# Neighbour-list building for the sparse layer: row numbers folded into the rank, list scatters split over two DRAM buffers per half, and a new schedule for scatter, fetch and turn

A Trainium2 kernel in Tile, reviewed for correctness before it was run.

## The reference

~~~python
import numpy as np
import jax
import jax.numpy as jnp
def _softmax(x, axis=-1):
    return jax.nn.softmax(x, axis=axis)
def _gelu(x):
    return jax.nn.gelu(x, approximate=True)
def _silu(x):
    return jax.nn.silu(x)
def _sigmoid(x):
    return jax.nn.sigmoid(x)
def _layernorm(x, axis=-1, eps=1e-5):
    m = jnp.mean(x, axis=axis, keepdims=True)
    v = jnp.var(x, axis=axis, keepdims=True)
    return (x - m) / jnp.sqrt(v + eps)
def _scatter_add(tgt, idx, src, axis=0):
    return tgt.at[idx].add(src)
def _segment_sum(src, seg, n):
    return jax.ops.segment_sum(src, seg, n)
kernel_name = 'mk_adj_preln_d2_adj_512_f6270d'
def setup_inputs(seed: int = 0):
    np.random.seed(seed)
    _w = jnp.asarray
    def _rec_inputs():
        import jax
        import jax.numpy as jnp
        _gk = jax.random.key(seed)
        x = -0.0002928 + 1 * jax.random.normal(jax.random.fold_in(_gk, 1), (4096, 512), jnp.float32)
        _a = jax.random.bernoulli(jax.random.fold_in(_gk, 2), 0.00390625, (4096, 4096))
        _a = jnp.logical_or(_a, jnp.swapaxes(_a, -1, -2))
        _a = jnp.logical_or(_a, jnp.eye(4096, dtype=bool))
        _af = _a.astype(jnp.float32)
        _af = _af * jax.random.uniform(jax.random.fold_in(_gk, 3), (4096, 4096), jnp.float32, 0.05, 1)
        adj = _af
        return x, adj
    x, adj = _rec_inputs()
    def _L0_gnn_setup():
        import jax, jax.numpy as jnp
        import numpy as np
        N = 8192
        DIN = 512
        DOUT = 512
        key = jax.random.key(seed)
        k1, k2, k3 = jax.random.split(key, 3)
        x = jax.random.normal(k1, (N, DIN), dtype=jnp.float32)
        adj = jax.random.uniform(k2, (N, N), dtype=jnp.float32)
        W = jax.random.normal(k3, (DIN, DOUT), dtype=jnp.float32) * (1.0 / np.sqrt(DIN))
        b = jnp.zeros((DOUT,), dtype=jnp.float32)
        return {'x': x, 'adj': adj, 'W': W, 'b': b}
    _L0_gnn_all = _L0_gnn_setup()
    _L0_gnn_in = {k: v for k, v in _L0_gnn_all.items() if k in ('W', 'b', )}
    del _L0_gnn_all
    def _L1_gnn_setup():
        import jax, jax.numpy as jnp
        import numpy as np
        ALPHA = 0.2
        NEG_INF = -1000000000000.0
        key = jax.random.key(seed)
        k1, k2, k3, k4, k5 = jax.random.split(key, 5)
        N, F = (4096, 512)
        inp = jax.random.normal(k1, (N, F), dtype=jnp.float32)
        adj = jax.random.randint(k2, (N, N), 0, 2).astype(jnp.float32)
        W = jax.random.normal(k3, (F, F), dtype=jnp.float32) * (1.414 / np.sqrt(F))
        a = jax.random.normal(k4, (2 * F, 1), dtype=jnp.float32) * 0.05
        wtrans = jax.random.normal(k5, (2 * F, F), dtype=jnp.float32) * (1.414 / np.sqrt(1.5 * F))
        return {'inp': inp, 'adj': adj, 'W': W, 'a': a, 'wtrans': wtrans}
    _L1_gnn_all = _L1_gnn_setup()
    _L1_gnn_in = {k: v for k, v in _L1_gnn_all.items() if k in ('W', 'a', 'wtrans', )}
    del _L1_gnn_all
    return {
        "x": x,
        "adj": adj,
        "L0_gnn_W": _L0_gnn_in["W"],
        "L0_gnn_b": _L0_gnn_in["b"],
        "L1_gnn_W": _L1_gnn_in["W"],
        "L1_gnn_a": _L1_gnn_in["a"],
        "L1_gnn_wtrans": _L1_gnn_in["wtrans"],
    }
def reference(x, adj, L0_gnn_W, L0_gnn_b, L1_gnn_W, L1_gnn_a, L1_gnn_wtrans):
    import jax
    import jax.numpy as jnp
    def _L0_gnn_ref(x, adj, W, b):
        import jax, jax.numpy as jnp
        import numpy as np
        N = 8192
        DIN = 512
        DOUT = 512
        rowsum = adj.sum(axis=1)
        d_inv_sqrt = jnp.where(rowsum > 0, rowsum ** (-0.5), 0.0)
        normalized_adj = d_inv_sqrt[:, None] * adj * d_inv_sqrt[None, :]
        support = normalized_adj @ x
        out = support @ W + b
        return jax.nn.relu(out)
    def _L1_gnn_ref(inp, adj, W, a, wtrans):
        import jax, jax.numpy as jnp
        import numpy as np
        ALPHA = 0.2
        NEG_INF = -1000000000000.0
        F_out = W.shape[1]
        h = inp @ W
        Wh1 = h @ a[:F_out, :]
        Wh2 = h @ a[F_out:, :]
        e = jax.nn.leaky_relu(Wh1 + Wh2.T, ALPHA)
        mask = adj > 0
        attention = jax.nn.softmax(jnp.where(mask, e, NEG_INF), axis=1)
        negative_attention = -jax.nn.softmax(jnp.where(mask, -e, NEG_INF), axis=1)
        h_prime = attention @ inp
        h_prime_negative = negative_attention @ inp
        h_prime_double = jnp.concatenate([h_prime, h_prime_negative], axis=1)
        new_h_prime = h_prime_double @ wtrans
        return jax.nn.elu(new_h_prime)
    h = jnp.maximum(_layernorm(x, axis=-1), 0.0)
    x = x + _L0_gnn_ref(h, adj, L0_gnn_W, L0_gnn_b)
    h = jnp.maximum(_layernorm(x, axis=-1), 0.0)
    x = x + _L1_gnn_ref(h, adj, L1_gnn_W, L1_gnn_a, L1_gnn_wtrans)
    return x
~~~

## The kernel before

This version passed the check below.

Parts that the change does not touch are left out, as marked.

~~~python
from contextlib import ExitStack
from functools import partial
import concourse.bass as bass
import concourse.tile as tile
from concourse import bass_isa, mybir
from concourse._compat import with_exitstack
F32 = mybir.dt.float32
U8 = mybir.dt.uint8
U16 = mybir.dt.uint16
I32 = mybir.dt.int32
BF16 = mybir.dt.bfloat16
AF = mybir.ActivationFunctionType
ALU = mybir.AluOpType
AX = mybir.AxisListType
PSUM = bass.MemoryType.PSUM
DRAM = bass.MemoryType.DRAM
P = 128
IB = 512
GROUPS = ((28, 4), (16, 4), (20, 4), (0, 4), (4, 4), (8, 4), (12, 4), (26, 2), (24, 2))
PAIR0 = 16
PAIR1 = 20
AHEAD = 4
Y_PARTS = (9, 10, 13)
T_PARTS = (7, 9)
EPS = 1e-5
ALPHA = 0.2
NEG = -1e12
RB = 64
SB = 32
NE = 8
CODES = (2, 6, 4, 36, 38, 34, 35, 16, 24, 8)
SORTED = tuple(sorted(CODES))
CAPS = (88, 40, 88, 64, 32, 48, 40, 88, 40, 88)
SHARES = (0.104, 0.0297, 0.104, 0.068, 0.0193, 0.0382, 0.0297, 0.104, 0.0297, 0.104)
NTAB = 8
LISTED = (8, 6, 7)
CHUNKS = (8, 7, 7)
ENDS = (5, 3)
BOTH = (10, 12, 13)
HALVES = (
# ... lines 41 to 43 left out
ROW_T = 512
ROW_W = 516
ROW = 644
MAXS = 40.0
TINY = 2.0**-110
def dense_layer1(
    tc, adj_t, wtrans, out, x1_dram, table, s_all, t_all, ident, ones, load_adj_t, bank
):
    nc = tc.nc
    N, F = out.shape
    NJ, NB, NT, FC = N // P, N // IB, IB // P, F // P
    NP = NJ // 2
    QJ, QR = NJ // NE, N // NE + 1
    nm = {}
    run_max = {}
    with tc.tile_pool(name="inp", bufs=1) as inp_pool, tc.tile_pool(
        name="nm_even", bufs=1
    ) as nm_even, tc.tile_pool(name="nm_odd", bufs=1) as nm_odd, tc.tile_pool(
        name="ain1", bufs=2
    ) as ain, tc.tile_pool(name="mrow", bufs=1) as mrow, tc.tile_pool(
        name="q", bufs=2
    ) as qpool, tc.tile_pool(name="wt", bufs=1) as wt_pool, tc.tile_pool(
        name="rows", bufs=1
    ) as rows, tc.tile_pool(name="tmp", bufs=1) as tmp, tc.tile_pool(
        name="p", bufs=3
    ) as p_pool, tc.tile_pool(name="u", bufs=1) as u_pool, tc.tile_pool(
        name="work1", bufs=1
    ) as work, tc.tile_pool(name="small1", bufs=2) as small:
        nt_all = small.tile([P, NJ], F32, tag="nt_all", name="nt_all", bufs=1)
        nc.vector.tensor_scalar(nt_all, t_all, -1.0, None, ALU.mult)
        t02_all = small.tile([P, NJ], F32, tag="t02_all", name="t02_all", bufs=1)
        nc.vector.tensor_scalar(t02_all, t_all, ALPHA, None, ALU.mult)
        inp = []
        for j in range(NJ):
            h = inp_pool.tile([P, F], F32, tag=f"inp{j}", name=f"inp{j}")
# ... lines 79 to 81 left out
        def make_mask(pool, b, jp, at):
            m = pool.tile([P, 2, IB], U8, tag=f"nm{jp}", name=f"nm{b}_{jp}")
            nc.vector.tensor_scalar(m, at, 0.0, None, ALU.is_le)
            nm[b, jp] = m
        def fold_max(b, j):
            m = nm[b, j // 2][:, j % 2, :]
            if j == 0:
                run_max[b] = [
                    mrow.tile([P, IB], F32, tag=f"run{g}", name=f"run{g}_{b}") for g in range(2)
                ]
            for g, bias in enumerate((t_all, nt_all)):
                r = run_max[b][g]
                q = r if j == 0 else qpool.tile([P, IB], F32, tag="q", name=f"q{b}_{j}_{g}")
# ... lines 95 to 97 left out
        wt_sb = wt_pool.tile([P, 2 * FC, F], F32, name="wt_sb")
# ... lines 99 to 105 left out
        def make_rows(b):
            def tile_of(pool, tag):
                return pool.tile([P, IB], F32, tag=tag, name=f"{tag}_{b}")
            s_ps = bank(f"s_ps{b}")
            for it in range(NT):
                k = b * NT + it
                s_bc = small.tile([P, P], F32, tag="s_bc", name=f"s_bc{k}")
# ... lines 113 to 138 left out
        def weights_tile(b, g, j):
            a_row, b_row = row[b][g]
            p = p_pool.tile([P, IB], F32, tag="p", name=f"p{b}_{g}_{j}")
# ... lines 142 to 156 left out
        def inverse_sums(b, g, total):
# ... lines 158 to 166 left out
            rl = small.tile([P, NT], F32, tag=f"rl{g}", name=f"rl{b}_{g}")
# ... lines 168 to 171 left out
        def finish1(b, u, rl0, total1):
            rl = (rl0, inverse_sums(b, 1, total1))
            for it in range(NT):
                j = b * NT + it
                x1 = work.tile([P, F], F32, tag="x1", name=f"x1_{j}")
# ... lines 177 to 187 left out
                y = work.tile([P, F], F32, tag="y", name=f"y1_{j}", bufs=1)
# ... lines 189 to 192 left out
                e = work.tile([P, F], F32, tag="e", name=f"e{j}")
# ... lines 194 to 202 left out
        for b in range(NB):
            u, total, rl0 = {}, {}, None
            for g in range(2):
                acc = [bank(f"u{b}_{g}_{c}") for c in range(FC)]
                total[g] = small.tile([P, IB], F32, tag=f"tot{g}", name=f"tot{b}_{g}", bufs=1)
# ... lines 208 to 231 left out
                u[g] = u_pool.tile([P, FC, IB], F32, tag=f"u{g}", name=f"u_sb{b}_{g}")
# ... lines 233 to 252 left out
):
    nc = tc.nc
    N, F = x.shape
    NJ = N // P
    NP = NJ // 2
    FC = F // P
    RC = N // 4
    NR = N // RB
    NH = NR // 4
    EN = N // NE
    EJ = NJ // NE
    ER = EN + 1
    NC = sum(LISTED)
    FIRST = LISTED[0] * P
    MID = (LISTED[0] + LISTED[1]) * P
    LEN = NC * P
    STR = LEN + 3 * P
    TURN = 3
    TROWS = NH * STR // P // TURN
    RPT = NR // NTAB
    TT = RPT * RB // P
    late0, n_late = GROUPS[-1]
    tab0, tab1 = PAIR0 // TT, PAIR1 // TT
    NK = len(CAPS)
    OUTER, INNER = ENDS[0] * P, ENDS[1] * P
    sbuf = partial(tc.tile_pool, reuse_waits="tile")
    const = ctx.enter_context(sbuf(name="const", bufs=1))
    ps = ctx.enter_context(tc.tile_pool(name="ps", bufs=8, space=PSUM))
    dram = ctx.enter_context(tc.tile_pool(name="dram", bufs=1, space=DRAM))
    def bank(name):
        return ps.tile([P, 512], F32, tag="ps", name=name)
    ones = const.tile([P, P], F32, name="ones")
    nc.vector.memset(ones, 1.0)
    ident = const.tile([P, P], F32, name="ident")
    with sbuf(name="init", bufs=1) as init:
        column = init.tile([P, P], F32, name="column")
# ... lines 289 to 296 left out
    d_all = const.tile([P, NJ], F32, name="d_all")
    s_all = const.tile([P, NJ], F32, name="s_all")
    t_all = const.tile([P, NJ], F32, name="t_all")
    base = const.tile([P, 1], F32, name="base")
    nc.vector.tensor_copy(base, line[:, 0:1])
    eighth = const.tile([P, 1], F32, name="eighth")
    def make_base():
        nc.vector.memset(eighth, 0.0)
        for e in range(1, NE):
            step = const.tile([P, 1], F32, tag="step", name=f"step{e}")
            nc.vector.tensor_scalar(step, base, e * NH - 0.5, None, ALU.is_gt)
            nc.vector.tensor_tensor(eighth, eighth, step, ALU.add)
        nc.vector.tensor_scalar(base, eighth, float(ER), float(EN), ALU.mult, ALU.add)
    sign = const.tile([P, 1], F32, name="sign")
    for k in range(P // SB):
        nc.gpsimd.memset(sign[k * SB : (k + 1) * SB, :], (1.0, -1.0)[k % 2])
    idx = [const.tile([P, NH, STR // P], I32, name=f"idx{g}") for g in range(2)]
    count = const.tile([P, 2, NK], F32, name="count")
    bounds = const.tile([P, NK], F32, name="bounds")
    for k, c in enumerate(SORTED):
        nc.gpsimd.memset(bounds[:, k : k + 1], 0.5 - c)
    listed = const.tile([P, 2, NK], F32, name="listed")
    room = [const.tile([NH, 1], F32, name=f"room{g}") for g in range(2)]
    x1_dram = [dram.tile([P, F], F32, tag=f"x1d{j}", name=f"x1d{j}") for j in range(NJ)]
    table = [
        dram.tile([NE * ER, ROW], I32, tag=f"table{g}", name=f"table{g}") for g in range(NTAB)
    ]
    s_dram = dram.tile([N], F32, tag="sd", name="sd")
    wa_dram = dram.tile([2, F], F32, tag="wad", name="wad")
    lst_dram = [dram.tile([NH * STR, 1], F32, tag=f"ld{g}", name=f"ld{g}") for g in range(2)]
    def rows_of(g, e):
        return table[g][e * ER : e * ER + EN, :].rearrange("(k p) c -> p k c", p=P)
    def load_adj_t(pool, b, jp):
        at = pool.tile([P, 2, IB], F32, tag="ain", name=f"at{b}_{jp}")
        nc.sync.dma_start(
            out=at,
            in_=adj_t[jp * 2 * P : (jp + 1) * 2 * P, b * IB : (b + 1) * IB].rearrange(
# ... lines 334 to 336 left out
        return at
    steps = [(c, r) for c in range(NK) for r in range(CAPS[c] // 8)]
    def place(c, n, side):
        p = SHARES[c]
        return (n + side * 6 * (n * (1 - p)) ** 0.5) / p
    def window(n):
        c, r = steps[n]
        lo = max(8 * r, int(place(c, 8 * r, -1)) // 8 * 8) if r else 0
        return min(lo, EN - 64), min(EN, int(place(c, 8 * r + 8, 1)) // 8 * 8 + 8 + P)
    def list_round(g, n):
        c, r = steps[n]
        if r == 0:
            keys[g] = make_pool.tile([P, EN], F32, tag="key", name=f"key{g}_{c}")
            lst[g] = make_pool.tile([P, max(CAPS)], F32, tag="lst", name=f"lst{g}_{c}", bufs=6)
            nc.vector.scalar_tensor_tensor(
                keys[g], codes[g], float(CODES[c]), rank, ALU.is_equal, ALU.mult
            )
        lo, hi = window(n)
        key, top = keys[g][:, lo:hi], lst[g][:, 8 * r : 8 * r + 8]
        nc.vector.max(top, key)
        if r + 1 < CAPS[c] // 8:
            nc.vector.match_replace(key, top, key, 0.0)
    def count_listed(g, c, lst):
        one = make_pool.tile([P, EN], F32, tag="flag16", name=f"listed{g}_{c}")[:, : CAPS[c]]
        k = SORTED.index(CODES[c])
        nc.scalar.activation(
            one, lst[:, : CAPS[c]], AF.Sign, accum_out=listed[:, g, k : k + 1]
        )
    def table_rows(g, c, lst):
        li = lst[:, : CAPS[c]]
        nc.scalar.activation(li, li, AF.Identity, bias=base, scale=-1.0)
        return li
    def join(g, li, n):
        c, e = n // NE, n % NE
        return nc.gpsimd.indirect_dma_start(
            out=lst_dram[g][:, :],
            out_offset=bass.IndirectOffsetOnAxis(ap=off[g][:, e, c : c + 1], axis=0),
            in_=li[e * NH : (e + 1) * NH, :],
            in_offset=None,
        )
    def fetch_lists(g, pool, queue):
        rows = pool.tile([TROWS, TURN * P], F32, tag="deal", name=f"deal{g}", bufs=1)
        queue.dma_start(
            out=rows.rearrange("r (c p) -> r c p", p=P),
            in_=lst_dram[g].rearrange("(c r p) o -> r c (p o)", c=TURN, p=P),
        )
        return rows
    def turn_lists(g, rows, pin):
        turned = bank(f"deal_ps{g}")
        for c in range(TURN):
            i = nc.tensor.transpose(
                turned[:, c * TROWS : (c + 1) * TROWS],
                rows[:, c * P : (c + 1) * P],
                ident[:TROWS, :TROWS],
            )
            if pin:
                tc.keep_in_program_order(i)
        return turned
    def keep_lists(g, turned):
        nc.vector.tensor_copy(idx[g].rearrange("p b k -> p (b k)"), turned[:, : NH * STR // P])
    def mean_var(pool, xt, name, pin):
        st = pool.tile([P, 6], F32, tag="st", name=f"st{name}")
# ... lines 399 to 401 left out
        mv = pool.tile([P, 2], F32, tag="mv", name=f"mv{name}")
# ... lines 403 to 405 left out
    later_tables = [*range(tab1 + 1, NTAB), *range(tab0)]
    def put_row(queue, g, j, h):
        return queue.dma_start(
            out=rows_of(g, j // EJ)[:, j % EJ, :ROW_W], in_=h.bitcast(I32)
        )
    def copy_rows(queue, g, j, n):
        r = j // EJ * ER + j % EJ * P
        return queue.dma_start(
            out=table[g][r : r + n * P, :ROW_W], in_=table[tab0][r : r + n * P, :ROW_W]
        )
    def gather(gt, n, a, pin=False):
        c = sum(LISTED[:a])
        for k in range(LISTED[a]):
# ... lines 419 to 433 left out
    def scores(s, z, t):
# ... lines 435 to 437 left out
        )
    def exps(z, p, bound=False, pin=False, leaky=True):
        if leaky:
            nc.vector.scalar_tensor_tensor(z, z, ALPHA, z, ALU.mult, ALU.max)
# ... lines 442 to 448 left out
    def mask_out(r, p, mask):
        m = mask[:, :, r % RPT * RB : (r % RPT + 1) * RB]
        m = m.rearrange("p k (h i) -> p k h i", h=2)
        for g in range(2):
            e = p[:, :, :, g]
            nc.vector.scalar_tensor_tensor(e, m, 0.0, e, ALU.is_gt, ALU.mult)
    def half_products(r, u, p, row, chunks, end=True, pin=False, begin=True):
        for ks in zip(*chunks):
            for h, k in enumerate(ks):
# ... lines 458 to 466 left out
    def tree(pool, r, q, half, tag="tree", bufs=3):
        t = pool.tile([P, half, 2 * RB], F32, tag=tag, name=f"tree{r}", bufs=1)
# ... lines 469 to 473 left out
        total = pool.tile([P, 2 * RB], F32, tag="total", name=f"total{r}", bufs=bufs)
# ... lines 475 to 480 left out
    def invert_sums(pool, r, cs, pin=False):
        rl = pool.tile([P, 1], F32, tag="rl", name=f"rl{r}")
# ... lines 483 to 487 left out
    def turn_u(r, u, ut, pin=False):
        tp = ps.tile([P, FC, 2, 2, SB], F32, tag="ps", name=f"tp{r}")
# ... lines 490 to 499 left out
    late_m = late_mask.tile([P, EJ, TT * P], U8, name="late_m")
    with sbuf(name="y0", bufs=1) as y_pool, sbuf(name="wa", bufs=1) as wa_pool, sbuf(name="bits", bufs=4) as bits_pool, sbuf(name="small0", bufs=4) as small, ExitStack() as rest, ExitStack() as lists:
        list_pool = lists.enter_context(sbuf(name="list", bufs=1, side="right"))
        tally = [list_pool.tile([P, EN], I32, name=f"tally{g}") for g in range(2)]
        def list_tables(pool):
            rank = pool.tile([P, EN], F32, name="rank")
# ... lines 506 to 512 left out
            before = pool.tile([P, NE + 1, NH], F32, name="before")
            start = pool.tile([NH, 1], F32, name="start")
# ... lines 515 to 523 left out
        off = [list_pool.tile([NH, NE, NK], I32, name=f"off{g}") for g in range(2)]
        others_of = [list_pool.tile([P, EJ], F32, name=f"others{g}") for g in range(2)]
# ... lines 526 to 532 left out
        def fill_before():
            nc.vector.memset(before[:, 0, :], 0.0)
            for e in range(NE):
                nc.vector.tensor_tensor(
                    before[:, e + 1, :], before[:, e, :], ident[:, e * NH : (e + 1) * NH], ALU.add
                )
        codes, keys, lst = {}, {}, {}
        b_bc = wa_pool.tile([P, F], F32, name="b_bc")
        wa_bc = [wa_pool.tile([P, F], F32, tag=f"wa{g}", name=f"wa{g}") for g in range(2)]
        y_tiles = {}
        for k in (2, 1, 0):
            y_tiles[k] = y_pool.tile([P, Y_PARTS[k] * F], F32, tag=f"y{k}", name=f"y{k}")
# ... lines 545 to 547 left out
        def block_codes(g, b):
            if b == 0:
                codes[g] = code = make_pool.tile(
                    [P, EN], BF16, tag="code", name=f"code{g}", bufs=2
                )
            else:
                keys[g] = code = make_pool.tile([P, EN], F32, tag="key", name=f"code_b{g}")
            bits = make_pool.tile([P, EN], I32, tag="flag16", name=f"flag16_{g}_{b}")
            one = nc.vector.tensor_scalar
            one(bits, tally[g], 63 << 12 * b, None, ALU.bitwise_and)
            one(code, bits, 0.0, None, ALU.is_gt)
            one(bits, tally[g], 63 << 12 * b + 6, None, ALU.bitwise_and)
            one(bits, bits, 0.0, 2.0, ALU.is_gt, ALU.mult)
            nc.vector.tensor_tensor(code, code, bits, ALU.add)
        def join_codes(g):
            both = make_pool.tile([P, EN], F32, tag="flag16", name=f"both{g}")
            op, code = nc.vector.tensor_tensor, codes[g]
            op(both, code, keys[g], ALU.min)
            nc.vector.tensor_scalar(both, both, 0.0, 32.0, ALU.is_gt, ALU.mult)
            three = nc.vector.scalar_tensor_tensor
# ... lines 568 to 571 left out
        def count_nodes(g):
            signs = make_pool.tile([P, NK + 1], F32, tag="signs", name=f"signs{g}")
            nc.gpsimd.memset(signs[:, NK:], -float(EN))
            for k in range(NK):
                above = make_pool.tile([P, EN], F32, tag="flag16", name=f"above{g}_{k}")
# ... lines 577 to 589 left out
        def sum_counts(g):
            o_ps = places[g] = ps.tile([NH, NE + 1, NK + 1], F32, tag="ps", name=f"o_ps{g}")
# ... lines 592 to 597 left out
        def make_places(g):
            o_ps = places.pop(g)
            o = make_pool.tile([NH, NE, NK], F32, tag="o", name=f"o{g}")
            tot = make_pool.tile([NH, NK], F32, tag="tot", name=f"tot{g}")
# ... lines 602 to 604 left out
            begin = make_pool.tile([NH, NK], F32, tag="begin", name=f"begin{g}")
            free = make_pool.tile([NH, 6], F32, tag="free", name=f"free{g}")
# ... lines 607 to 636 left out
        def load_bias(ln_pool):
            b_row = ln_pool.tile([1, F], F32, tag="b_row", name="b_row", bufs=1)
            nc.scalar.dma_start(out=b_row, in_=b0)
            nc.gpsimd.partition_broadcast(b_bc, b_row)
        def load_weights(ln_pool):
            a_sb = small.tile([P, 2 * FC], F32, tag="a_sb", name="a_sb", bufs=1)
            nc.scalar.dma_start(out=a_sb, in_=a_cols)
            w1t = []
            for c in range(FC):
                w1t.append(ln_pool.tile([P, F], F32, tag="w1t", name=f"w1t{c}", bufs=FC))
                nc.scalar.dma_start(out=w1t[c], in_=w1_t[c * P : (c + 1) * P, :])
            return a_sb, w1t
        def weight_rows(a_sb, w1t):
# ... lines 650 to 654 left out
            row = turned_pool.tile([2, F], F32, tag="wa_row", name="wa_row", bufs=1)
# ... lines 656 to 659 left out
        def normalize(out, xt, name):
            mv = mean_var(small, xt, name, False)
            r = small.tile([P, 2], F32, tag="rr", name=f"rr{name}")
# ... lines 663 to 669 left out
        def load_x(x_pool, queue, j):
            xs[j] = x_pool.tile([P, F], F32, tag="xt", name=f"xt{j}")
            queue.dma_start(out=xs[j], in_=x[j * P : (j + 1) * P, :])
        def study_x(j):
            mv = mean_var(small, xs[j], f"a{j}", False)
            r = rrs[j] = small.tile([P, 2], F32, tag="rr", name=f"rra{j}")
# ... lines 676 to 678 left out
        def norm_x(j):
# ... lines 680 to 684 left out
            hxs[j] = hx_pool.tile([P, F], F32, tag="hx", name=f"hx{j}")
# ... lines 686 to 691 left out
        def keep_x(j, tp):
            hx_t[j] = turned_pool.tile([P, F], F32, tag="hx_t", name=f"hx_t{j}", bufs=4)
            nc.vector.tensor_copy(hx_t[j], tp)
        def load_adj(ain, j):
            ars[j] = []
            for c in range(4):
                ar = ain.tile([P, RC], F32, tag="ain", name=f"ar{j}_{c}")
# ... lines 699 to 702 left out
        def sum_part(j, c):
            if c == 0:
                parts[j] = small.tile([P, 4], F32, tag="part", name=f"part{j}")
# ... lines 706 to 708 left out
        def mark_part(j, c):
            m = mark_pool.tile([P, RC], BF16, tag="mark", name=f"mark{j}_{c}")
# ... lines 711 to 747 left out
        def degree(j):
            rs = rss[j] = small.tile([P, 2], F32, tag="rs", name=f"rs{j}")
            nc.vector.tensor_reduce(rs[:, 0:1], parts.pop(j), AX.X, ALU.add)
            nc.vector.tensor_scalar(rs[:, 1:2], rs[:, 0:1], TINY, None, ALU.max)
            nc.vector.reciprocal(rs[:, 1:2], rs[:, 1:2])
        def scale(yp, j):
            rs = rss.pop(j)
            nc.scalar.activation(rs[:, 1:2], rs[:, 1:2], AF.Sqrt)
# ... lines 756 to 763 left out
        def pack(pool, i0, j0, at, pin=False):
# ... lines 765 to 769 left out
            elif k == 0:
                masks[i0] = pool.tile([P, EJ, w], U8, tag="m", name=f"m{i0}_{j0}")
# ... lines 772 to 790 left out
        def load_xr(j):
            xrs[j] = xin.tile([P, F], F32, tag="xr", name=f"xr{j}")
# ... lines 793 to 796 left out
        def new_y(work, j):
            return work.tile([P, F], F32, tag="y", name=f"y{j}", bufs=4)
# ... lines 799 to 861 left out
        def new_rows(pool, n):
            rows = [pool.tile([P, ROW_W], F32, tag=f"h{k}", name=f"h{k}", bufs=1) for k in range(n)]
# ... lines 864 to 866 left out
        def spread_s(i0, n, pool):
# ... lines 868 to 871 left out
            row = pool.tile([4, P], F32, tag="s_row", name=f"s_row{i0}", bufs=1)
# ... lines 873 to 876 left out
        def load_at(pool, i0, n, j0, nj):
            at = pool.tile([P, nj, n * P], F32, tag="at", name=f"at{i0}_{j0}")
# ... lines 879 to 890 left out
        H = F // 2
# ... lines 892 to 903 left out
        def sum_at(pool, at, n, name):
            a = blocks_of(at, n)
            q, w = a.shape[1], a.shape[4]
            t = pool.tile([P, 4, q, w], F32, tag="sums", name=name)
# ... lines 908 to 913 left out
        def multiply_blocks(acc, n, jp, at, t):
            a, q = blocks_of(at, n), jp % (at.shape[1] // 2)
            ya, yb, s = y0[2 * jp], y0[2 * jp + 1], ty[jp]
            def product(x, out, left, right, first, final=False):
                i = nc.tensor.matmul(
                    out,
# ... lines 920 to 932 left out
            for x in range(n // 2):
                p16, p23, p45, _ = acc[x]
                product(x, p16[:, :H], a[:, q, 0, 0], ya[:, :H], True)
                product(x, p16[:, H:], t[:, 1, q], s[:, 0], False)
                product(x, p45[:, :H], a[:, q, 1, 1], s[:, 2], True)
                product(x, p45[:, H:], t[:, 0, q], ya[:, H:], False)
                product(x, p23[:, :H], a[:, q, 1, 0], yb[:, :H], True)
                product(x, p23[:, H:], t[:, 3, q], yb[:, H:], False)
                if not last:
                    seventh(x)
        i0, n = GROUPS[0]
        with sbuf(name="w0", bufs=1) as w0_pool, sbuf(name="ain", bufs=9) as ain, sbuf(name="xs", bufs=5) as x_pool, sbuf(name="at6", bufs=5) as at_pool, sbuf(name="turned", bufs=1) as turned_pool, sbuf(name="bits6", bufs=3) as bits6, sbuf(name="hx", bufs=2) as hx_pool, sbuf(name="marks", bufs=6) as mark_pool, sbuf(name="ln", bufs=3) as ln_pool:
            def clear():
                dummy = ln_pool.tile([P, F], F32, tag="w1t", name="dummy", bufs=FC)
                dummy = dummy[:, : NH * STR // P]
                nc.gpsimd.memset(dummy, float(EN))
                for g in range(2):
                    nc.gpsimd.dma_start(
                        out=lst_dram[g].rearrange("(p n) o -> p (n o)", p=P), in_=dummy
                    )
                zero = ln_pool.tile([P, F], F32, tag="w1t", name="zero", bufs=FC)
                zero = zero[:, : ROW // 2].bitcast(I32)
                nc.gpsimd.memset(zero, 0)
                for g in range(NTAB):
                    nc.gpsimd.dma_start(
                        out=table[g].rearrange("(e r) (a c) -> e r a c", r=ER, a=2)[:, EN],
                        in_=zero[:NE].unsqueeze(1).to_broadcast([NE, 2, ROW // 2]),
                    )
                late = rows_of(tab0, late0 // EJ)[:, late0 % EJ : late0 % EJ + n_late, :]
                for k in range(n_late):
                    nc.gpsimd.dma_start(
                        out=late[:, k].rearrange("p (a c) -> p a c", a=2),
                        in_=zero.unsqueeze(1).to_broadcast([P, 2, ROW // 2]),
                    )
            turned_pool.tile([P, 24], F32, name="fill")
            junk = mark_pool.tile([P, RC], BF16, name="junk", bufs=1)
            weight = mark_pool.tile([P, 63], BF16, name="weight", bufs=1)
# ... lines 970 to 973 left out
            w0_sb = w0_pool.tile([P, FC, F], F32, name="w0_sb")
# ... lines 975 to 977 left out
            with tc.manual_schedule(engines=order):
# ... lines 979 to 983 left out
                warm = small.tile([P, 1], F32, tag="warm", name="warm0", bufs=1)
# ... lines 985 to 1014 left out
                for j in range(NJ):
# ... lines 1016 to 1054 left out
                    if j == NJ - 5:
                        weight_rows(*vectors)
        pending = (GROUPS[0], partial(evict, i0, acc))
        listing, joining, later = [], ([], []), []
        verdict = ready = None
        def join_some(n):
            for _ in range(n):
                for g in (1, 0):
                    if joining[g]:
                        joining[g].pop(0)()
        def fetch(g):
            dealt[g] = fetch_lists(g, small, nc.gpsimd)
        def turn(g):
            dealt[g] = turn_lists(g, dealt[g], True)
            later.append((2, partial(keep, g)))
        def keep(g):
            keep_lists(g, dealt.pop(g))
        def wait_steps():
            now = [x for x in later if x[0] == 0]
            later[:] = [(n - 1, f) for n, f in later if n]
            for _, f in now:
                f()
        def start_counts(g):
            dealt[g] = count_nodes(g)
        def end_counts(g):
            keep_counts(g, dealt.pop(g))
            later.append((1, partial(sum_counts, g)))
        def make_codes(g):
            listing.extend(partial(block_codes, g, b) for b in range(2))
            listing.append(partial(join_codes, g))
            listing.append(partial(start_counts, g))
        def make_lists(g, c):
            def rows_and_joins():
                count_listed(g, c, lst[g])
                li = table_rows(g, c, lst[g])
                joining[g].extend(partial(join, g, li, m) for m in range(c * NE, (c + 1) * NE))
                if g and c == NK - 1:
                    joining[g].append(partial(fetch, g))
            for n, (k, r) in enumerate(steps):
                if n == 3 and c == 0:
                    listing.append(partial(end_counts, g))
                if n == 9 and c == 0:
                    listing.append(partial(make_places, g))
                if k == c:
                    listing.append(partial(list_round, g, n))
                if k == c and r + 1 == CAPS[c] // 8:
                    listing.append(rows_and_joins)
        def judge(small):
            ok = small.tile([P, 8], F32, tag="ok", name="ok", bufs=1)
            nc.gpsimd.memset(ok, 1.0)
            pin = tc.keep_in_program_order
            pin(nc.vector.tensor_tensor(listed, listed, count, ALU.is_equal))
            for g in range(2):
                nc.vector.tensor_reduce(ok[:, 4 + g : 5 + g], listed[:, g], AX.X, ALU.min)
            pin(nc.vector.tensor_tensor(room[0], room[0], room[1], ALU.min))
            nc.vector.tensor_scalar(ok[:NH, 0:1], room[0], 0.0, None, ALU.is_ge)
            pin(nc.vector.tensor_reduce(ok[:, 1:2], d_all, AX.X, ALU.min))
            nc.vector.tensor_scalar(ok[:, 1:2], ok[:, 1:2], 0.0, None, ALU.is_gt)
            for g, vec in enumerate((s_all, t_all)):
                sq = small.tile([P, NJ], F32, tag="sq", name=f"sq{g}", bufs=1)
                pin(nc.vector.tensor_tensor(sq, vec, vec, ALU.mult))
                nc.vector.tensor_reduce(ok[:, 2 + g : 3 + g], sq, AX.X, ALU.max)
                nc.vector.tensor_scalar(
                    ok[:, 2 + g : 3 + g], ok[:, 2 + g : 3 + g], MAXS * MAXS, None, ALU.is_le
                )
            bad = small.tile([P, 1], F32, tag="bad", name="bad", bufs=1)
# ... lines 1121 to 1123 left out
        def count_bad(bad):
# ... lines 1125 to 1128 left out
            verdict = const.tile([1, 1], I32, name="verdict")
# ... lines 1130 to 1149 left out
        def leads(b):
            return (6, 4) if GROUPS[b][1] == 2 else (4, 2)
        def finisher(b, work, ys, rows, prod, copies):
            (p0, pn), n = GROUPS[b - 1], GROUPS[b][1]
            order = [p0 + k for k in ((0, 2, 1, 3) if b > 1 and pn == 4 else range(pn))]
# ... lines 1155 to 1181 left out
        def load_next_xr(i0, n):
            for k in (0, n // 2):
                load_xr(i0 + k)
        def group(b, work, at_pool, sum_pool, step, prod, rows):
            nonlocal pending, ready
            i0, n = GROUPS[b]
# ... lines 1188 to 1226 left out
            pending = (GROUPS[b], partial(join_blocks, i0, n, acc))
        def last_group(work, at_pool, step, prod, rows):
            b = len(GROUPS) - 1
            i0, n = GROUPS[b]
# ... lines 1231 to 1263 left out
            def keep_even(x):
                e = prod(f"e{x}")
                nc.scalar.copy(e, acc[x, 0])
                return e
            def join(x, e):
                y = new_y(work, i0 + x)
                nc.vector.tensor_tensor(y, acc[x, 1], e, ALU.add)
# ... lines 1271 to 1273 left out
        def early_pair(work, at_pool, prod, rows):
            late = ctx.enter_context(sbuf(name="late", bufs=1, side="right"))
            late_h = late.tile([P, n_late, ROW_W], F32, name="late_h")
            nc.gpsimd.memset(late_h[:, :, ROW_T + 1 :], 0.0)
            ut0 = late.tile([P, 2, FC, P], F32, name="ut0")
            s_row = late.tile([P, 4 * P], F32, name="s_first")
# ... lines 1280 to 1286 left out
            def gather0(a):
                pool, tag = ((t_pool, "t1"), (y_pool, "y0"), (t_pool, "t0"))[a]
                gts[a] = pool.tile([P, CHUNKS[a], ROW], I32, tag=tag, name=f"g0_{a}")
# ... lines 1290 to 1295 left out
            def begin_weights0(r):
                nk = slots0(r)
                z = scratch.tile([P, n_most, RB], F32, tag="z", name=f"z{r}")[:, :nk]
# ... lines 1299 to 1320 left out
            def late_weights(r, p, s, pool, bound):
                z = pool.tile([P, n_late, RB], F32, tag="zl", name=f"zl{r}", bufs=2)
# ... lines 1323 to 1326 left out
            def product0(r):
                u0[r] = bank(f"u{r}")
                def row(k):
                    gt, k0, n = parts0(r)[k >= parts0(r)[1][1]]
                    return gt[:, k - k0, :F].bitcast(F32)
                half_products(r, u0[r], ps0[r], row, HALVES[r % 2], False, r == blocks[0])
            def late_product0(r):
                def row(k):
                    return late_h[:, k - slots0(r), :F]
                late = range(slots0(r), slots0(r) + n_late)
                half_products(r, u0[r], ps0[r], row, (late, late), begin=False)
                sum0(r, late)
            def end0(n, small, work):
                r = blocks[n]
                rl = invert_sums(small, r, sums0[r], True)
                u = work.tile([P, F], F32, tag="us", name=f"us{r}")
                nc.scalar.activation(u, u0[r], AF.Copy, scale=rl)
                return partial(turn_u, r, u, ut0, True)
            def step(jp):
                nonlocal p_pair
                if jp == 0:
                    turn(1)
# ... lines 1349 to 1359 left out
                if jp == 10:
                    p_pair = y_pool.tile(
# ... lines 1362 to 1405 left out
        for k in (1, 0):
            t_tiles[k] = t_pool.tile([P, T_PARTS[k], 3, H], F32, tag=f"t{k}", name=f"t{k}")
        xin = rest.enter_context(sbuf(name="xin", bufs=2))
        make_pool = lists.enter_context(sbuf(name="make", bufs=1, side="right"))
        with sbuf(name="work0", bufs=2) as work, sbuf(name="rows0", bufs=1) as row_pool, sbuf(name="sums", bufs=3) as sum_pool, sbuf(name="at", bufs=6) as at_pool:
            def prod(name):
                return work.tile([P, F], F32, tag="q", name=name, bufs=1)
            with tc.manual_schedule(engines=order - {engine.PE}):
                rows = new_rows(row_pool, 3)
                ready = preparer(1, at_pool, sum_pool)
                for jp in range(leads(1)[0]):
# ... lines 1417 to 1419 left out
                for b in range(1, len(GROUPS) - 1):
                    def step(jp):
                        if jp == 0 and b == 1:
                            for c in range(NK):
                                for g in (1, 0):
                                    if c == 0:
                                        make_codes(g)
                                    make_lists(g, c)
                        if b == 1:
                            n = 3 if jp > 13 else 1 if jp > 6 else 0
                        else:
                            n = (0, 1, 1, 1)[jp] if jp < 4 else 3 if jp < 14 else 30 - 2 * jp
                        for _ in range(n):
                            if listing:
                                listing.pop(0)()
                        join_some(2)
                        wait_steps()
                    group(b, work, at_pool, sum_pool, step, prod, rows)
                while listing:
                    listing.pop(0)()
                join_some(2 * NK * NE)
                lists.close()
                late_h, ut0, late_weights, keep_late, end0, s_row = early_pair(work, at_pool, prod, rows)
    def sparse_layer1():
        nonlocal verdict
        with ExitStack() as pools:
# ... lines 1446 to 1450 left out
            def pad(n):
                hole = pool(f"pad{n}", 1)
                hole.tile([P, n // 4], F32, name=f"pad{n}")
            wts = []
            def part_of_wt(g):
                wts.append(pool(f"wt{g}", 1).tile([P, FC, F], F32, name=f"wt{g}"))
# ... lines 1457 to 1474 left out
            def load_s(k):
                srow[k] = s_pool.tile([P, 4 * P], F32, tag="s", name=f"s{k}")
# ... lines 1477 to 1479 left out
            def gather1(n, a):
                k = pairs.index(n)
                gt = g_pools[k % 2, a].tile([P, CHUNKS[a], ROW], I32, tag="g", name=f"g{a}_{n}")
# ... lines 1483 to 1489 left out
            def weights(r):
                nk = sum(CHUNKS[r % 2 : r % 2 + 2])
                most = CHUNKS[0] + CHUNKS[1]
                p = p_pool.tile([P, most, 2, 2, SB], F32, tag="p", name=f"p{r}")[:, :nk]
                s = srow[r // 8][:, r % 8 * RB : (r % 8 + 1) * RB]
                for gt, k, n in parts(r):
                    z = bank(f"z{r}_{k}")[:, : n * RB].rearrange("p (k c) -> p k c", c=RB)
                    scores(s, z, gt[:, :, ROW_T : ROW_T + 1].bitcast(F32))
                    y = tmp.tile([P, n, RB], F32, tag=f"y{n}", name=f"y{r}_{k}")
# ... lines 1499 to 1502 left out
                total = small.tile([P, 2 * RB], F32, tag="total", name=f"total{r}", bufs=3)
# ... lines 1504 to 1509 left out
            def weigh_late(r):
                lates[r] = late_pool.tile([P, n_late, 2, 2, SB], F32, tag="pl", name=f"pl{r}")
                s = srow[r // 8][:, r % 8 * RB : (r % 8 + 1) * RB]
                late_weights(r, lates[r], s, small, False)
            def product(r):
# ... lines 1515 to 1525 left out
                us[r] = work.tile([P, F], F32, tag="us", name=f"us{r}")
                nc.scalar.activation(us[r], u, AF.Copy, scale=rl)
            def turn(r):
                if r % 2 == 0:
                    uts[r // 2] = ut_pool.tile([P, 2, FC, P], F32, tag="ut", name=f"ut{r // 2}")
# ... lines 1531 to 1544 left out
            def finish1(j):
                x1 = work.tile([P, F], F32, tag="x1", name=f"x1_{j}")
# ... lines 1547 to 1550 left out
                e = work.tile([P, F], F32, tag="eo", name=f"eo{j}", bufs=1)
                nc.vector.tensor_scalar(e, po, 0.0, None, ALU.min)
                nc.scalar.activation(e, e, AF.Exp)
                y = work.tile([P, F], F32, tag="y", name=f"y1_{j}", bufs=1)
# ... lines 1555 to 1583 left out
            for k, r in enumerate(order):
# ... lines 1585 to 1589 left out
                if k % 6 == 1 and k // 6 < len(later_tables):
                    for j, n in GROUPS[-3 if k > 12 else -2 :]:
                        tc.keep_in_program_order(copy_rows(nc.sync, later_tables[k // 6], j, n))
                if k + 4 - k % 2 < len(order):
                    for a in ((0,), (1, 2))[k % 2]:
                        gather1(order[k + 4 - k % 2] // 2, a)
                if k + 2 < len(order):
                    weights(order[k + 2])
                    if wanted and order[k + 2] % 8 == 7:
                        load_s(wanted.pop(0))
                if k:
                    turn(order[k - 1])
                if k == 1:
                    spread_s(late0, n_late, deal)
                    project1(PAIR0, 0)
                if k == 2:
                    finish1(PAIR0)
                if k == 8:
                    dealt = fetch_lists(0, deal, nc.sync)
                if k == 11:
                    keep_lists(0, turn_lists(0, dealt, False))
                if k == 40:
                    bad = judge(small)
                if k == 48:
                    verdict = count_bad(bad)
                if k % 2 and k > 1:
                    project1(order[k - 3] // 2, 0)
                elif k > 2:
                    finish1(order[k - 4] // 2)
            finish1(order[-3] // 2)
            turn(order[-1])
            project1(order[-1] // 2, 0)
            finish1(order[-1] // 2)
# ... lines 1623 to 1633 left out
def kernel(x, adj, L0_gnn_W, L0_gnn_b, L1_gnn_W, L1_gnn_a, L1_gnn_wtrans):
# ... lines 1635 to 1650 left out
    args = [
        nc.dram_tensor(k, v.shape, mybir.dt.from_np(v.dtype), kind="ExternalInput").ap()
        for k, v in arrays.items()
    ]
    args.append(nc.dram_tensor("out", (n, f), F32, kind="ExternalOutput").ap())
# ... lines 1656 to 1660 left out
~~~

## The change

The change removes the per-code activation that turned ranks into table rows. It adds the eighth's offset to `rank` once, so listed values are already reversed row numbers and 0 means "no node". Each half's list is scattered into `TURNS` DRAM buffers, even eighths in one and odd eighths in the other, so that neighbouring indirect DMAs do not wait for each other. `keep_lists` then combines the buffers by subtracting both from `NE * ER - 1`. Half 1 is now listed completely before half 0, which lets one code tile and four list tiles suffice.

~~~diff
--- before.py
+++ after.py
@@ -36,8 +36,9 @@
 LISTED = (8, 6, 7)
 CHUNKS = (8, 7, 7)
 ENDS = (5, 3)
 BOTH = (10, 12, 13)
+TURNS = 2
 HALVES = (
     ((0, 1, 2, 3, 4, 10, 11, 12, 13, 14), (3, 4, 5, 6, 7, 8, 9, 10, 11, 14)),
     ((0, 1, 2, 3, 4, 6, 9, 10, 11, 12, 13), tuple(range(11))),
 )
@@ -305,9 +306,12 @@
         for e in range(1, NE):
             step = const.tile([P, 1], F32, tag="step", name=f"step{e}")
             nc.vector.tensor_scalar(step, base, e * NH - 0.5, None, ALU.is_gt)
             nc.vector.tensor_tensor(eighth, eighth, step, ALU.add)
-        nc.vector.tensor_scalar(base, eighth, float(ER), float(EN), ALU.mult, ALU.add)
+        nc.vector.tensor_scalar(
+            base, eighth, -float(ER), float((NE - 1) * ER), ALU.mult, ALU.add
+        )
+        nc.vector.tensor_scalar(rank, rank, base, None, ALU.add)
     sign = const.tile([P, 1], F32, name="sign")
     for k in range(P // SB):
         nc.gpsimd.memset(sign[k * SB : (k + 1) * SB, :], (1.0, -1.0)[k % 2])
     idx = [const.tile([P, NH, STR // P], I32, name=f"idx{g}") for g in range(2)]
@@ -322,9 +326,12 @@
         dram.tile([NE * ER, ROW], I32, tag=f"table{g}", name=f"table{g}") for g in range(NTAB)
     ]
     s_dram = dram.tile([N], F32, tag="sd", name="sd")
     wa_dram = dram.tile([2, F], F32, tag="wad", name="wad")
-    lst_dram = [dram.tile([NH * STR, 1], F32, tag=f"ld{g}", name=f"ld{g}") for g in range(2)]
+    lst_dram = [
+        [dram.tile([NH * STR, 1], F32, tag=f"ld{g}{x}", name=f"ld{g}{x}") for x in range(TURNS)]
+        for g in range(2)
+    ]
     def rows_of(g, e):
         return table[g][e * ER : e * ER + EN, :].rearrange("(k p) c -> p k c", p=P)
     def load_adj_t(pool, b, jp):
         at = pool.tile([P, 2, IB], F32, tag="ain", name=f"at{b}_{jp}")
@@ -346,9 +353,9 @@
     def list_round(g, n):
         c, r = steps[n]
         if r == 0:
             keys[g] = make_pool.tile([P, EN], F32, tag="key", name=f"key{g}_{c}")
-            lst[g] = make_pool.tile([P, max(CAPS)], F32, tag="lst", name=f"lst{g}_{c}", bufs=6)
+            lst[g] = make_pool.tile([P, max(CAPS)], F32, tag="lst", name=f"lst{g}_{c}", bufs=4)
             nc.vector.scalar_tensor_tensor(
                 keys[g], codes[g], float(CODES[c]), rank, ALU.is_equal, ALU.mult
             )
         lo, hi = window(n)
@@ -361,25 +368,21 @@
         k = SORTED.index(CODES[c])
         nc.scalar.activation(
             one, lst[:, : CAPS[c]], AF.Sign, accum_out=listed[:, g, k : k + 1]
         )
-    def table_rows(g, c, lst):
-        li = lst[:, : CAPS[c]]
-        nc.scalar.activation(li, li, AF.Identity, bias=base, scale=-1.0)
-        return li
     def join(g, li, n):
         c, e = n // NE, n % NE
         return nc.gpsimd.indirect_dma_start(
-            out=lst_dram[g][:, :],
+            out=lst_dram[g][e % TURNS][:, :],
             out_offset=bass.IndirectOffsetOnAxis(ap=off[g][:, e, c : c + 1], axis=0),
             in_=li[e * NH : (e + 1) * NH, :],
             in_offset=None,
         )
-    def fetch_lists(g, pool, queue):
-        rows = pool.tile([TROWS, TURN * P], F32, tag="deal", name=f"deal{g}", bufs=1)
+    def fetch_lists(g, x, pool, queue):
+        rows = pool.tile([TROWS, TURN * P], F32, tag="deal", name=f"deal{g}{x}", bufs=1)
         queue.dma_start(
             out=rows.rearrange("r (c p) -> r c p", p=P),
-            in_=lst_dram[g].rearrange("(c r p) o -> r c (p o)", c=TURN, p=P),
+            in_=lst_dram[g][x].rearrange("(c r p) o -> r c (p o)", c=TURN, p=P),
         )
         return rows
     def turn_lists(g, rows, pin):
         turned = bank(f"deal_ps{g}")
@@ -391,10 +394,14 @@
             )
             if pin:
                 tc.keep_in_program_order(i)
         return turned
-    def keep_lists(g, turned):
-        nc.vector.tensor_copy(idx[g].rearrange("p b k -> p (b k)"), turned[:, : NH * STR // P])
+    def keep_lists(g, x, turned):
+        i, t = idx[g].rearrange("p b k -> p (b k)"), turned[:, : NH * STR // P]
+        if x == 0:
+            nc.vector.tensor_scalar(i, t, -1.0, float(NE * ER - 1), ALU.mult, ALU.add)
+        else:
+            nc.vector.tensor_tensor(i, i, t, ALU.subtract)
     def mean_var(pool, xt, name, pin):
         st = pool.tile([P, 6], F32, tag="st", name=f"st{name}")
         i = nc.vector.bn_stats(st, xt)
         if pin:
@@ -546,11 +553,9 @@
         rrs, mvs, hxs, rss = {}, {}, {}, {}
         masks, marks = {}, {}
         def block_codes(g, b):
             if b == 0:
-                codes[g] = code = make_pool.tile(
-                    [P, EN], BF16, tag="code", name=f"code{g}", bufs=2
-                )
+                codes[g] = code = make_pool.tile([P, EN], F32, tag="code", name=f"code{g}")
             else:
                 keys[g] = code = make_pool.tile([P, EN], F32, tag="key", name=f"code_b{g}")
             bits = make_pool.tile([P, EN], I32, tag="flag16", name=f"flag16_{g}_{b}")
             one = nc.vector.tensor_scalar
@@ -944,13 +949,14 @@
         with sbuf(name="w0", bufs=1) as w0_pool, sbuf(name="ain", bufs=9) as ain, sbuf(name="xs", bufs=5) as x_pool, sbuf(name="at6", bufs=5) as at_pool, sbuf(name="turned", bufs=1) as turned_pool, sbuf(name="bits6", bufs=3) as bits6, sbuf(name="hx", bufs=2) as hx_pool, sbuf(name="marks", bufs=6) as mark_pool, sbuf(name="ln", bufs=3) as ln_pool:
             def clear():
                 dummy = ln_pool.tile([P, F], F32, tag="w1t", name="dummy", bufs=FC)
                 dummy = dummy[:, : NH * STR // P]
-                nc.gpsimd.memset(dummy, float(EN))
+                nc.gpsimd.memset(dummy, 0.0)
                 for g in range(2):
-                    nc.gpsimd.dma_start(
-                        out=lst_dram[g].rearrange("(p n) o -> p (n o)", p=P), in_=dummy
-                    )
+                    for x in range(TURNS):
+                        nc.gpsimd.dma_start(
+                            out=lst_dram[g][x].rearrange("(p n) o -> p (n o)", p=P), in_=dummy
+                        )
                 zero = ln_pool.tile([P, F], F32, tag="w1t", name="zero", bufs=FC)
                 zero = zero[:, : ROW // 2].bitcast(I32)
                 nc.gpsimd.memset(zero, 0)
                 for g in range(NTAB):
@@ -1054,22 +1060,19 @@
                         vectors = load_weights(ln_pool)
                     if j == NJ - 5:
                         weight_rows(*vectors)
         pending = (GROUPS[0], partial(evict, i0, acc))
-        listing, joining, later = [], ([], []), []
+        listing, joining, later = [], [], []
         verdict = ready = None
-        def join_some(n):
-            for _ in range(n):
-                for g in (1, 0):
-                    if joining[g]:
-                        joining[g].pop(0)()
-        def fetch(g):
-            dealt[g] = fetch_lists(g, small, nc.gpsimd)
-        def turn(g):
+        def fetch(g, x):
+            dealt[g] = fetch_lists(g, x, small, nc.gpsimd)
+        def turn(g, x):
             dealt[g] = turn_lists(g, dealt[g], True)
-            later.append((2, partial(keep, g)))
-        def keep(g):
-            keep_lists(g, dealt.pop(g))
+            later.append((2, partial(keep, g, x)))
+        def keep(g, x):
+            keep_lists(g, x, dealt.pop(g))
+            if x + 1 < TURNS:
+                fetch(g, x + 1)
         def wait_steps():
             now = [x for x in later if x[0] == 0]
             later[:] = [(n - 1, f) for n, f in later if n]
             for _, f in now:
@@ -1078,28 +1081,27 @@
             dealt[g] = count_nodes(g)
         def end_counts(g):
             keep_counts(g, dealt.pop(g))
             later.append((1, partial(sum_counts, g)))
-        def make_codes(g):
+        def make_lists(g):
+            def count_and_join(c):
+                count_listed(g, c, lst[g])
+                joining.extend(
+                    partial(join, g, lst[g], m) for m in range(c * NE, (c + 1) * NE)
+                )
+                if g and c == NK - 1:
+                    joining.append(partial(fetch, g, 0))
             listing.extend(partial(block_codes, g, b) for b in range(2))
             listing.append(partial(join_codes, g))
             listing.append(partial(start_counts, g))
-        def make_lists(g, c):
-            def rows_and_joins():
-                count_listed(g, c, lst[g])
-                li = table_rows(g, c, lst[g])
-                joining[g].extend(partial(join, g, li, m) for m in range(c * NE, (c + 1) * NE))
-                if g and c == NK - 1:
-                    joining[g].append(partial(fetch, g))
-            for n, (k, r) in enumerate(steps):
-                if n == 3 and c == 0:
+            for n, (c, r) in enumerate(steps):
+                if n == 3:
                     listing.append(partial(end_counts, g))
-                if n == 9 and c == 0:
+                if n == 9:
                     listing.append(partial(make_places, g))
-                if k == c:
-                    listing.append(partial(list_round, g, n))
-                if k == c and r + 1 == CAPS[c] // 8:
-                    listing.append(rows_and_joins)
+                listing.append(partial(list_round, g, n))
+                if r + 1 == CAPS[c] // 8:
+                    listing.append(partial(count_and_join, c))
         def judge(small):
             ok = small.tile([P, 8], F32, tag="ok", name="ok", bufs=1)
             nc.gpsimd.memset(ok, 1.0)
             pin = tc.keep_in_program_order
@@ -1343,10 +1345,8 @@
                 nc.scalar.activation(u, u0[r], AF.Copy, scale=rl)
                 return partial(turn_u, r, u, ut0, True)
             def step(jp):
                 nonlocal p_pair
-                if jp == 0:
-                    turn(1)
                 wait_steps()
                 if jp == 6:
                     load_own(gts[1], PAIR0)
                 if jp == 0:
@@ -1419,26 +1419,26 @@
                 keep_tally(1)
                 for b in range(1, len(GROUPS) - 1):
                     def step(jp):
                         if jp == 0 and b == 1:
-                            for c in range(NK):
-                                for g in (1, 0):
-                                    if c == 0:
-                                        make_codes(g)
-                                    make_lists(g, c)
+                            make_lists(1)
+                            make_lists(0)
                         if b == 1:
                             n = 3 if jp > 13 else 1 if jp > 6 else 0
                         else:
                             n = (0, 1, 1, 1)[jp] if jp < 4 else 3 if jp < 14 else 30 - 2 * jp
-                        for _ in range(n):
-                            if listing:
-                                listing.pop(0)()
-                        join_some(2)
+                        if b == 6 and jp in (2, 8):
+                            turn(1, jp // 6)
+                        for todo, n in ((listing, n), (joining, 3)):
+                            for _ in range(n):
+                                if todo:
+                                    todo.pop(0)()
                         wait_steps()
                     group(b, work, at_pool, sum_pool, step, prod, rows)
                 while listing:
                     listing.pop(0)()
-                join_some(2 * NK * NE)
+                while joining:
+                    joining.pop(0)()
                 lists.close()
                 late_h, ut0, late_weights, keep_late, end0, s_row = early_pair(work, at_pool, prod, rows)
     def sparse_layer1():
         nonlocal verdict
@@ -1603,12 +1603,12 @@
                     spread_s(late0, n_late, deal)
                     project1(PAIR0, 0)
                 if k == 2:
                     finish1(PAIR0)
-                if k == 8:
-                    dealt = fetch_lists(0, deal, nc.sync)
-                if k == 11:
-                    keep_lists(0, turn_lists(0, dealt, False))
+                if k in (8, 11):
+                    rows0 = fetch_lists(0, k // 11, deal, nc.sync)
+                if k in (10, 13):
+                    keep_lists(0, k // 13, turn_lists(0, rows0, False))
                 if k == 40:
                     bad = judge(small)
                 if k == 48:
                     verdict = count_bad(bad)
~~~

## The check

The check is the build for the chip, then a run in the instruction-level simulator with its race detector on. The run must end, and the outputs must be finite and agree with the reference within bounds. The ways it can end:

A. it passes
B. a data race: two accesses to the same memory (SBUF, PSUM or DRAM) that nothing orders, a PSUM bank conflict among them
C. a semaphore race: a wait that different increments can meet, or an increment or clear that is not ordered with a wait and can change what the wait sees
D. deadlock or hang: instructions wait on each other for ever, whether the build finds the cycle, the simulator stops, or the run times out
E. NaN or inf turns up in an output or on the way
F. wrong values: finite, but they differ from the reference by more than the check allows
G. a read of memory that was never written or still holds another tile's data, or an access out of bounds
H. the build refuses the kernel: no space, an operand or instruction that the hardware rules do not allow, or a check of the builder such as low-precision accumulation
I. the chip stops the program with an error

## The review, before the run

**Row arithmetic.** EN = 512, ER = 513, NE = 8. The old `scale=-1.0, bias=base` form needs rank = 512 − pos. The new rank is 512 − pos + (7 − e)·513, and `keep_lists` computes 4103 − value = e·513 + pos, which is correct. A zero gives 4103 = 7·513 + 512, the last eighth's zero row, and `clear` writes that row for every eighth. The smallest real value is 1, so `AF.Sign` still counts properly. All values are exact in F32.

**Merging two buffers.** Each position should hold a value in at most one buffer and 0 in the other. `nc.gpsimd.memset(dummy, 0.0)` provides the background. Padding past an eighth's real count is harmless only while it is zero or a later join overwrites it, so past that count the scatter should write only zeros, such as `max` produces.

**Source of the scatter: the least trusted place.** Previously `table_rows` returned `li = lst[:, : CAPS[c]]`, and `join` sent that slice. Now `count_and_join` passes `partial(join, g, lst[g], m)`, the whole tile. `join` still reads `in_=li[e * NH : (e + 1) * NH, :]`. The tile is `[P, max(CAPS)]`, so 88 columns go out for every code.

`list_round` writes only `lst[g][:, 8 * r : 8 * r + 8]` for r < CAPS[c] // 8. Nothing clears the rest.
- c = 0: CAPS 88, all 88 columns written, safe.
- c = 1: CAPS 40, columns 40..87 of a new tile are read without a write.
- c = 3: columns 64..87. c = 4: columns 32..87, in a slot that with `bufs=4` last held c = 0's list.

The first eight joins of g = 1, c = 1 therefore read 48 columns that this tile never wrote. The bytes are either untouched memory or an earlier tile's data. `count_listed` still slices to CAPS, so only the DMA does this.

Later writes would not hide it. Code 1 averages 0.0297·512 ≈ 15 nodes per eighth. Its eighth 7 goes to buffer 1 and leaves garbage at off+40..off+87. Code 2 starts near off+15, but its first write to buffer 1 (eighth 1) starts about 53 later, near off+68. Roughly 28 bad entries remain and would be subtracted into `idx`, giving bad gather rows. The read itself should be refused first.

**Slots.** Listing is FIFO, g = 1 then g = 0, so one F32 `code` slot (the same bytes as two BF16) and one `key` slot recycle in order. There are about 93 listing entries and 80 joins per half, at up to three of each per step; four `lst` slots look sufficient.

**Fetch and turn, half 1.** By the end of b = 3, 83 entries are popped, so list 1 ends in b = 4. Its fetch is issued well before b = 6. The turn at jp 2 leads to `keep` at jp 4, which fetches buffer 1. The turn at jp 8 is kept at jp 10. `jp // 6` gives 0 and 1. This is before `early_pair` gathers.

**Half 0.** `k // 11` and `k // 13` select 0 then 1, with fetches at 8 and 11 and keeps at 10 and 13. The single `deal` slot is read by the transposes before its reuse.

**PSUM.** The deal bank is now held for two steps inside a 4-block group. The finisher's bank use is not fully visible, so a slot cycle is a small risk. `sum_counts` already holds a bank in such groups.

**DRAM ordering.** Joins on one buffer overlap and rely on tile ordering, as before. The two buffers are separate tiles.

**dtypes.** The I32 − F32 subtract has a precedent in `block_codes`, which adds I32 to a float tile. `rank` in `make_base` must already be built when that helper is called; the call is not shown.

Chances: A 5%, B 1%, C 1%, D 4%, E 6%, F 6%, G 73%, H 3%, I 1%.
Forecast: G.

## The result

The version read memory that it had not written, or went out of bounds.

~~~text
RuntimeError: Attempt to read data for sbuf tensor lst1_1_3444 (id: 749) accessed memory that's partially uninitialized
~~~

## The repair

A later version passed the same check. Against the failing version:

~~~diff
--- before.py
+++ after.py
@@ -1080,19 +1080,19 @@
         def start_counts(g):
             dealt[g] = count_nodes(g)
         def end_counts(g):
             keep_counts(g, dealt.pop(g))
             later.append((1, partial(sum_counts, g)))
         def make_lists(g):
             def count_and_join(c):
                 count_listed(g, c, lst[g])
                 joining.extend(
-                    partial(join, g, lst[g], m) for m in range(c * NE, (c + 1) * NE)
+                    partial(join, g, lst[g][:, : CAPS[c]], m) for m in range(c * NE, (c + 1) * NE)
                 )
                 if g and c == NK - 1:
                     joining.append(partial(fetch, g, 0))
             listing.extend(partial(block_codes, g, b) for b in range(2))
             listing.append(partial(join_codes, g))
             listing.append(partial(start_counts, g))
             for n, (c, r) in enumerate(steps):
                 if n == 3:
                     listing.append(partial(end_counts, g))
~~~

## Why

**The fault.** `list_round` makes every list the same width: `make_pool.tile([P, max(CAPS)], F32, tag="lst", ...)`, which is 88 columns. It fills only `lst[g][:, 8 * r : 8 * r + 8]` for `r` in `range(CAPS[c] // 8)`, so exactly `CAPS[c]` columns get written and nothing clears the rest.

Before the change, `table_rows` did two jobs. It converted ranks to rows, and it returned the slice `li = lst[:, : CAPS[c]]`. `join` received that slice, so its `in_=li[e * NH : (e + 1) * NH, :]` covered written columns only.

The change moved the conversion into `rank` and `keep_lists` and removed `table_rows`. The slice went with it: `partial(join, g, lst[g], m)` passes the whole tile. The `:` in `join` now means 88 columns for every code.

**How the message comes about.** Half 1 is listed first, by `make_lists(1)`. For c = 0, `CAPS[0]` is 88, so the full tile is written and its eight joins are clean. For c = 1, `CAPS[1]` is 40: five rounds of eight write columns 0 to 39, and a join reads 0 to 87. The 48 columns between were never written.

By its name pattern `lst{g}_{c}`, `lst1_1_3444` is g = 1, c = 1, the first list narrower than its tile. "Partially uninitialized" fits 40 written columns out of 88.

The message names no instruction, but the other readers of this tile in the printed code are ruled out. `count_listed` slices to `CAPS[c]`, and `match_replace` reads only the eight columns just written by `max`. That leaves the scatter.

**The repair.** One line does the work: `partial(join, g, lst[g][:, : CAPS[c]], m)`. It restores the old width, so each scatter moves only values that `max` produced: reversed row numbers, then zeros. `c` is the argument of `count_and_join`, so each partial is built with its own width.

This is a cure and does not merely silence the check. A memset of the tile would also have stopped the message, but would still have scattered 88 columns where the earlier version scattered `CAPS[c]` (not run). The repair diff holds no other changed line. The new row arithmetic, the two buffers per half, `bufs=4`, the single `code` slot and the new fetch and turn trips all stay and pass with it, so none of them caused this failure.

**Not settled.** Which of the eight joins of c = 1 raised the error is not shown. How much of the stray data would survive in `lst_dram` depends on the offsets in `off`, whose computation (it seems in `make_places`) is in lines left out. No run shows output values with the wide scatter.

## On a chip

Probably real harm, judged from the code alone and not run on a chip: up to 56 leftover columns per row (c = 4) would be scattered into `lst_dram`, and any nonzero ones that later joins do not overwrite would be subtracted into `idx` and could become wrong gather rows. How many survive depends on the offsets in `off`, whose computation is not shown.

## The review in hindsight

The review named the fault, the line and the first list to fail. The deciding step was to ask what the deleted `table_rows` had supplied besides arithmetic. It set `partial(join, g, lst[g], m)` against the old `li = lst[:, : CAPS[c]]`, then counted columns per code. That gave c = 0 as safe and c = 1 as the first bad one, which is the tensor in the message. It also checked that `count_listed` still slices, which left the DMA as the only faulty reader.

One part is weaker than it reads. "Roughly 28 bad entries remain" assumes that the list places run code by code and, within a code, eighth by eighth. The offsets in `off` are computed in lines left out (it seems in `make_places`, most of whose body is not printed), so the figure should have been marked as conditional. The forecast did not depend on it: the read of unwritten columns comes before any question of what survives in DRAM.

## What to carry to other kernels

When a helper is removed because its arithmetic moved elsewhere, list everything else it did: a slice, a cast or a copy that its return value carried to later readers. Where one tile shape of maximum size serves lists of several lengths, compare the written width with the read width for each length, since the longest case can pass and hide the fault. Check every consumer separately; here one reader kept its slice and the other lost it.
